# A change to a kernel

A Trainium2 kernel in raw Bass. Each change is traced through the code before it is run; then its result is given, and at the end why.

## The inputs

From the reference program:

~~~python
kernel_name = 'mk_macaron_d1_jaxref_r8_9af496'
~~~

The reference program's inputs, by name, type and shape:

~~~text
L0_attn_x: float32 [16, 256, 128]
L0_attn_W_in: float32 [256, 128]
L0_attn_conv_w: float32 [128, 1, 5]
L0_attn_conv_b: float32 [128]
L0_attn_a_param: float32 [128]
L0_attn_W_out: float32 [128, 128]
L0_attn_ln_w: float32 [128]
L0_attn_ln_b: float32 [128]
L0_ffn_router_weight: float32 [32, 128]
L0_ffn_router_bias: float32 [32]
L0_ffn_gate_w: float32 [32, 64, 128]
L0_ffn_up_w: float32 [32, 64, 128]
L0_ffn_down_w: float32 [32, 128, 64]
L0_ffn_shared_gate_w: float32 [128, 128]
L0_ffn_shared_up_w: float32 [128, 128]
L0_ffn_shared_down_w: float32 [128, 128]
~~~

## The kernel

This version passes the check below. Parts that the changes do not touch are left out, as marked.

~~~python
from contextlib import ExitStack
import concourse.bass as bass
from concourse import mybir
F32 = mybir.dt.float32
F32R = mybir.dt.float32r
ALU = mybir.AluOpType
ACT = mybir.ActivationFunctionType
AX = mybir.AxisListType
P = 128
SEQS, SEQ = 16, 256
BLK = 512
NBLK = SEQS * SEQ // BLK
TT = BLK // P
SB = BLK // SEQ
E, I = 32, 64
NPAIR = E * I // P
NT = NPAIR + 1
NG, PG = 4, E // 4
GTOP, TOP = 2, 4
SCALE = 2.5
K = 5
PADK = K // 2
EPS = 1e-5
FAR, GONE = -2.0e38, -3.0e38
LAG = 3
RING = 3
NBATCH = 14
def gate_tile(j):
    return 4 + 12 * (j // 4) + j % 4 if j < NPAIR else 52
def up_tile(j):
    return gate_tile(j) + (4 if j < NPAIR else 1)
def down_tile(j):
    return gate_tile(j) + (8 if j < NPAIR else 2)
WIN_G, WIN_V, WOUT, WROUTER = 0, 1, 2, 3
class Steps:
    def __init__(self, engine, sem, base):
        self.engine, self.sem, self.base, self.n = engine, sem, base, 0
    def done(self, instruction):
        instruction.then_inc(self.sem, 1)
        self.n += 1
    def wait(self):
        self.engine.wait_ge(self.sem, self.base + self.n)
def macaron_kernel(nc, x, W_in, conv_w, conv_b, a_param, W_out, ln_w, ln_b, router_w, router_b,
                   gate_w, up_w, down_w, sh_gate, sh_up, sh_down, out):
    x_blk = x.rearrange("a s d -> (a s) d").rearrange("(n t p) d -> n p t d", t=TT, p=P)
    out_blk = out.rearrange("a s d -> (a s) d").rearrange("(n t p) d -> n p t d", t=TT, p=P)
    with ExitStack() as ctx:
        def is_block(b, n):
            return isinstance(b, int) and b == n
        def sb(name, shape, dt=F32):
            return ctx.enter_context(nc.sbuf_tensor(name, shape, dt))
        def psum(name):
            return ctx.enter_context(nc.psum_tensor(name, [P, BLK], F32))
        def sem(name):
            return ctx.enter_context(nc.semaphore(name))
        gate_ps = [psum("gate_ps0"), psum("gate_ps1")]
        up_ps = [psum("up_ps0"), psum("up_ps1")]
        wb_ps = [psum("wb_ps0"), psum("wb_ps1")]
        down_ps = psum("down_ps")
        side = psum("side")
        side_td = side[:, :].rearrange("p (t d) -> p t d", t=TT)
        side_te = side_td[:, :, 0:E]
        raw = sb("raw", [P, NBATCH * 4, P])
        wt_hi = sb("wt_hi", [P, NBATCH * 4, P], F32R)
        wt_lo = sb("wt_lo", [P, NBATCH * 4, P], F32R)
        ident = sb("ident", [P, P])
        zeros = sb("zeros", [P, P])
        pick = sb("pick", [P, NPAIR, P], F32R)
        neg_half = sb("neg_half", [P, TT])
        eps = sb("eps", [P, TT])
        hold = sb("hold", [P, 1])
        beat_at = sb("beat_at", [P, NG, NG])
        bias_b = sb("bias_b", [P, E])
        lnw_b = sb("lnw_b", [P, P])
        lnb_b = sb("lnb_b", [P, P])
        taps = sb("taps", [P, K])
        taps_half = sb("taps_half", [P, K])
        cbias = sb("cbias", [P, 1])
        cbias_half = sb("cbias_half", [P, 1])
        a_raw = sb("a_raw", [P, 1])
        a_tanh = sb("a_tanh", [P, 1])
        ones = sb("ones", [P, BLK])
        decay = sb("decay", [P, BLK])
        silu_sb = [sb("silu_sb0", [P, BLK]), sb("silu_sb1", [P, BLK])]
        weighted = [sb("weighted0", [P, BLK]), sb("weighted1", [P, BLK])]
        hid = [sb(f"hid{n}", [P, BLK]) for n in range(RING)]
        hid_hi = [sb(f"hid_hi{n}", [P, BLK], F32R) for n in range(RING)]
        hid_lo = [sb(f"hid_lo{n}", [P, BLK], F32R) for n in range(RING)]
        LN = (1, 2, 3, 4)
        stats = {k: sb(f"stats{k}", [P, TT, 6]) for k in LN}
        meanvar = {k: sb(f"meanvar{k}", [P, TT, 2]) for k in LN}
        var_eps = {k: sb(f"var_eps{k}", [P, TT]) for k in LN}
        neg_mean = {k: sb(f"neg_mean{k}", [P, TT]) for k in LN}
        shift = {k: sb(f"shift{k}", [P, TT]) for k in LN}
        rstd = {k: sb(f"rstd{k}", [P, TT]) for k in LN}
        normed = {k: sb(f"normed{k}", [P, TT, P]) for k in LN}
        xT_hi = {k: sb(f"xT_hi{k}", [P, BLK], F32R) for k in (1, 2, 4)}
        xT_lo = {k: sb(f"xT_lo{k}", [P, BLK], F32R) for k in (1, 2, 4)}
        spare_xT = [sb("xT_hi_spare", [P, BLK], F32R), sb("xT_lo_spare", [P, BLK], F32R)]
        def spare(k, b):
            return k == 1 and is_block(b, 1) or k == 4 and is_block(b, NBLK - 1)
        def hi_of(k, b):
            return spare_xT[0][:, :] if spare(k, b) else xT_hi[k][:, :]
        def lo_of(k, b):
            return spare_xT[1][:, :] if spare(k, b) else xT_lo[k][:, :]
        x_ln = sb("x_ln", [P, TT, P])
        x_res = sb("x_res", [P, TT, P])
        x1 = sb("x1", [P, TT, P])
        x1_b = sb("x1_b", [P, TT, P])
        x2 = sb("x2", [P, TT, P])
        x2_kept = sb("x2_kept", [P, TT, P])
        x3 = sb("x3", [P, TT, P])
        ffn_sb = {k: sb(f"ffn_sb{k}", [P, BLK]) for k in (1, 4)}
        ffn_half = sb("ffn_half", [P, TT, P])
        gate_t = sb("gate_t", [P, BLK])
        val_pad = sb("val_pad", [P, SB, SEQ + 2 * PADK])
        conv = [sb("conv0", [P, SB, SEQ]), sb("conv1", [P, SB, SEQ])]
        gated = sb("gated", [P, BLK])
        y = sb("y", [P, BLK])
        y_hi = sb("y_hi", [P, BLK], F32R)
        y_lo = sb("y_lo", [P, BLK], F32R)
        res = sb("res", [P, TT, P])
        scaled = sb("scaled", [P, TT, P])
        tiny = sb("tiny", [P, TT, E])
        logit = sb("logit", [P, TT, E])
        logit_silu = sb("logit_silu", [P, TT, E])
        logit_inv = sb("logit_inv", [P, TT, E])
        score = sb("score", [P, TT, E])
        biased = sb("biased", [P, TT, E])
        hi4 = sb("hi4", [P, TT * NG, 4])
        lo4 = sb("lo4", [P, TT * NG, 4])
        hi2 = sb("hi2", [P, TT * NG, 2])
        lo2a = sb("lo2a", [P, TT * NG, 2])
        lo2b = sb("lo2b", [P, TT * NG, 2])
        lo2 = sb("lo2", [P, TT * NG, 2])
        hi1 = sb("hi1", [P, TT * NG, 1])
        lo1a = sb("lo1a", [P, TT * NG, 1])
        lo1b = sb("lo1b", [P, TT * NG, 1])
        lo1 = sb("lo1", [P, TT * NG, 1])
        gsum = sb("gsum", [P, TT, NG])
        gdiff = sb("gdiff", [P, TT, NG * NG])
        beats = sb("beats", [P, TT * NG, NG])
        grank = sb("grank", [P, TT * NG])
        gmask = sb("gmask", [P, TT * NG])
        masked0 = sb("masked0", [P, TT, E])
        masked = sb("masked", [P, TT, E + TOP])
        top8 = sb("top8", [P, TT, 8])
        replaced = sb("replaced", [P, TT, E + TOP])
        chosen = sb("chosen", [P, TT, E])
        wsum = sb("wsum", [P, TT])
        wsum_e = sb("wsum_e", [P, TT])
        winv = sb("winv", [P, TT])
        weight = sb("weight", [P, TT, E])
        w_tok = sb("w_tok", [P, TT, P], F32R)
        wT = {k: sb(f"wT{k}", [P, BLK], F32R) for k in (1, 4)}
        raw_loaded = [sem(f"raw_loaded{n}") for n in range(NBATCH)]
        vec_loaded = sem("vec_loaded")
        pool_const = sem("pool_const")
        dve_const = sem("dve_const")
        a_done = sem("a_done")
        w_transposed = sem("w_transposed")
        w_hi_done = sem("w_hi_done")
        w_lo_done = sem("w_lo_done")
        wb_ready = sem("wb_ready")
        gate_ready = sem("gate_ready")
        up_ready = sem("up_ready")
        silu_done = sem("silu_done")
        weighted_done = sem("weighted_done")
        hid_done = sem("hid_done")
        hid_hi_done = sem("hid_hi_done")
        hid_lo_done = sem("hid_lo_done")
        down_done = sem("down_done")
        ffn_copied = {k: sem(f"ffn_copied{k}") for k in (1, 4)}
        ffn_transposed = {k: sem(f"ffn_transposed{k}") for k in (1, 4)}
        ffn_added = {k: sem(f"ffn_added{k}") for k in (1, 4)}
        ln_stats = {k: sem(f"ln_stats{k}") for k in LN}
        ln_scale = {k: sem(f"ln_scale{k}") for k in LN}
        ln_normed = {k: sem(f"ln_normed{k}") for k in LN}
        xn_transposed = {k: sem(f"xn_transposed{k}") for k in (1, 2, 4)}
        xT_hi_done = {k: sem(f"xT_hi_done{k}") for k in (1, 2, 4)}
        xT_lo_done = {k: sem(f"xT_lo_done{k}") for k in (1, 2, 4)}
        logits_ready = {k: sem(f"logits_ready{k}") for k in (1, 4)}
        logit_silu_done = {k: sem(f"logit_silu_done{k}") for k in (1, 4)}
        route = {k: sem(f"route{k}") for k in (1, 4)}
        route_transposed = {k: sem(f"route_transposed{k}") for k in (1, 4)}
        wT_done = {k: sem(f"wT_done{k}") for k in (1, 4)}
        x_ln_loaded = sem("x_ln_loaded")
        x_res_loaded = sem("x_res_loaded")
        mix_gate_ready = sem("mix_gate_ready")
        mix_gate_done = sem("mix_gate_done")
        mix_val_ready = sem("mix_val_ready")
        mix_val_done = sem("mix_val_done")
        mix = sem("mix")
        first_tap_done = sem("first_tap_done")
        halved_done = sem("halved_done")
        y_hi_done = sem("y_hi_done")
        y_lo_done = sem("y_lo_done")
        mix_out_ready = sem("mix_out_ready")
        res_done = sem("res_done")
        x1_b_done = sem("x1_b_done")
        scaled_done = sem("scaled_done")
        x2_done = sem("x2_done")
        x2_kept_done = sem("x2_kept_done")
        stored = sem("stored")
        PREPARE = {"transpose 1": 1, "xT high 1": 1, "xT low 1": 1.5, "router 1": 2, "logits 1": 2.5,
                   "silu logits 1": 3, "route 1": (4.5, 5, 5.5, 6, 6.5, 8.5, 9, 9.5, 13.5, 14, 14.5)}
        CHAIN = {"copy ffn 1": 2, "transpose ffn 1": 3, "add ffn 1": 3.5, "stats 2": 4, "meanvar 2": 4,
                 "norm 2": 4, "normalise 2": 5, "add ln_b": 9, "transpose 2": 7, "xT high 2": 7,
                 "xT low 2": 7.5, "mixer gate": 9, "tanh gate": 9, "mixer value": 10, "copy value": 10,
                 "conv": (10.5, 11, 11.5, 12, 12.5, 13), "y high": 13, "y low": 13,
                 "mixer out": 15, "mixer sum": 15.5, "stats 3": 16.5}
        TAIL = {"meanvar 3": 0, "norm 3": 0, "normalise 3": 1.5, "scale 3": 2, "x2": 3, "stats 4": 3.5,
                "meanvar 4": 4, "norm 4": 4, "normalise 4": 5, "keep x2": 9, "transpose 4": 7,
                "xT high 4": 7, "xT low 4": 7.5, "router 4": 9, "logits 4": 9.5, "silu logits 4": 10,
                "route 4": (10.5, 11, 11.5, 12, 12.5, 13, 13.5, 14, 14.5, 15, 15.5)}
        OUTPUT = {"copy ffn 4": 2, "transpose ffn 4": 3, "halve ffn": 3, "add ffn 4": 6}
        NEXT = {"stats 1": 8, "meanvar 1": 8.5, "norm 1": 10, "normalise 1": 12}
        BOTH = {"copy ffn 1": 1, "transpose ffn 1": 2, "add ffn 1": 2, "stats 2": 2, "meanvar 2": 2, "norm 2": 2,
                "normalise 2": 3, "transpose 2": 4, "xT high 2": 4, "xT low 2": 4, "add ln_b": 6,
                "mixer gate": 5, "tanh gate": 5, "mixer value": 6, "copy value": 6,
                "conv": (6.5, 6.5, 7, 7, 7.5, 8), "y high": 8, "y low": 8, "mixer out": 9, "mixer sum": 9.5,
                "stats 3": 9.5, "meanvar 3": 9.5, "norm 3": 9, "normalise 3": 10, "scale 3": 9, "x2": 10.5,
                "stats 4": 10.5, "meanvar 4": 10.5, "norm 4": 10, "normalise 4": 12,
                "transpose 4": 13, "xT high 4": 13, "xT low 4": 13, "router 4": 13,
                "logits 4": 13, "silu logits 4": 13,
                "route 4": (13.5, 13.5, 14, 14.5, 15, 15.5, 15.5, 16.5, 16.5, 16.5, 16.5)}
        FIRST = {"norm 1": 0, "normalise 1": 0, "transpose 1": 3, "xT high 1": 3, "xT low 1": 3.5, "router 1": 5,
                 "logits 1": 5.5, "silu logits 1": 6,
                 "route 1": (6.5, 7, 8, 8.5, 9, 9.5, 10, 10.5, 11, 12, 13)}
        BOTH_SLOTS = NT + LAG
        AFTER_BOTH = {"stats 1": 5, "meanvar 1": 5.5, "norm 1": 7, "normalise 1": 7}
        PARTS = 11
        ROUTE = 32
        LOGITS_READ = 2
        MIX = K + 1
        block = ctx.enter_context(nc.Block())
        setup_banks = [gate_ps[0], gate_ps[1], up_ps[0], up_ps[1]]
        def setup_bank(n):
            return setup_banks[n % len(setup_banks)][:, :]
        def ffns_before(k, b):
            if k == 1:
                return 0 if is_block(b, 0) else b * 2 - 1
            return b * 2 + (1 if is_block(b, NBLK - 1) else 2)
        def first_tile(k, b):
            return ffns_before(k, b) * NT
        def first_pair(k, b):
            return ffns_before(k, b) * NPAIR
        def start_parity(k, b):
            if k == 1:
                return 0 if is_block(b, 0) else NT % 2
            return NT % 2 if is_block(b, NBLK - 1) else 0
        def ring_before(j):
            return RING if j >= RING else j + NT - max(m for m in range(NT) if m % RING == j)
        @block.sync
        def _(sp):
            def load_x_ln(b):
                if not is_block(b, 0):
                    sp.wait_ge(ln_normed[1], b)
                sp.dma_start(x_ln[:, :, :], x_blk[b]).then_inc(x_ln_loaded, 16)
            def load_x_res(b):
                if not is_block(b, 0):
                    sp.wait_ge(ffn_added[1], b)
                sp.dma_start(x_res[:, :, :], x_blk[b]).then_inc(x_res_loaded, 16)
            def store(b):
                sp.wait_ge(ffn_added[4], b + 1)
                sp.dma_start(out_blk[b], x3[:, :, :]).then_inc(stored, 16)
            load_x_ln(0)
            sp.dma_start(raw[:, WIN_G:WOUT, :], W_in.rearrange("(n p) h -> p n h", p=P))\
              .then_inc(raw_loaded[0], 16)
            sp.dma_start(raw[:, WOUT, :], W_out).then_inc(raw_loaded[0], 16)
            sp.wait_ge(dve_const, 1)
            sp.dma_start(raw[0:E, WROUTER, :], router_w).then_inc(raw_loaded[0], 16)
            gate_v = gate_w.rearrange("e i h -> (e i) h").rearrange("(n p) h -> p n h", p=P)
            up_v = up_w.rearrange("e i h -> (e i) h").rearrange("(n p) h -> p n h", p=P)
            down_v = down_w.rearrange("e h i -> h e i")
            for q in range(4):
                for n, (tile, view) in enumerate(((gate_tile, gate_v), (up_tile, up_v))):
                    sp.dma_start(raw[:, tile(4 * q):tile(4 * q) + 4, :], view[:, 4 * q:4 * q + 4, :])\
                      .then_inc(raw_loaded[1 + 3 * q + n], 16)
                dst = raw[:, down_tile(4 * q):down_tile(4 * q) + 4, :]
                sp.dma_start(dst.rearrange("p n (e i) -> p (n e) i", e=2), down_v[:, 8 * q:8 * q + 8, :])\
                  .then_inc(raw_loaded[3 + 3 * q], 16)
                if q == 0:
                    sp.dma_start(bias_b[:, :], router_b.partition_broadcast(P)).then_inc(vec_loaded, 16)
                    sp.dma_start(lnw_b[:, :], ln_w.partition_broadcast(P)).then_inc(vec_loaded, 16)
                    sp.dma_start(lnb_b[:, :], ln_b.partition_broadcast(P)).then_inc(vec_loaded, 16)
                    sp.dma_start(taps[:, :], conv_w.rearrange("d o k -> d (o k)")).then_inc(vec_loaded, 16)
                    sp.dma_start(cbias[:, :], conv_b.unsqueeze(1)).then_inc(vec_loaded, 16)
                    sp.dma_start(a_raw[:, :], a_param.unsqueeze(1)).then_inc(vec_loaded, 16)
            for n, w in enumerate((sh_gate, sh_up, sh_down)):
                sp.dma_start(raw[:, 52 + n, :], w).then_inc(raw_loaded[NBATCH - 1], 16)
            load_x_res(0)
            def step(i, first=False):
                load_x_res(i)
                load_x_ln(i + 1)
                store(i - 2)
            load_x_ln(2)
            load_x_res(1)
            with sp.Fori(2, NBLK - 1) as i:
                step(i)
            load_x_res(NBLK - 1)
            for b in range(NBLK - 3, NBLK):
                store(b)
            sp.wait_ge(stored, 16 * NBLK)
        @block.gpsimd
        def _(pool):
            def hidden_low(k, b, j):
                n = first_tile(k, b) + j
                s = j % RING
                pool.wait_ge(hid_hi_done, n + 1)
                nc.gpsimd.tensor_tensor(hid_lo[s][:, :], hid[s][:, :], hid_hi[s][:, :].bitcast(F32),
                                        ALU.subtract).then_inc(hid_lo_done, 1)
            def norm_scale(k, b):
                st = Steps(pool, ln_scale[k], b * 4)
                pool.wait_ge(ln_stats[k], b * 2 + 2)
                st.done(nc.gpsimd.tensor_tensor(neg_mean[k][:, :], zeros[:, 0:TT], meanvar[k][:, :, 0],
                                                ALU.subtract))
                st.done(nc.gpsimd.tensor_tensor(var_eps[k][:, :], meanvar[k][:, :, 1], eps[:, :], ALU.add))
                st.wait()
                st.done(nc.gpsimd.tensor_tensor(rstd[k][:, :], var_eps[k][:, :], neg_half[:, :], ALU.pow))
                st.wait()
                st.done(nc.gpsimd.tensor_tensor(shift[k][:, :], neg_mean[k][:, :], rstd[k][:, :], ALU.mult))
            def output_add(b):
                pool.wait_ge(halved_done, b + 1)
                if not is_block(b, 0):
                    pool.wait_ge(stored, b * 16)
                nc.gpsimd.tensor_tensor(x3[:, :, :], ffn_half[:, :, :], x2_kept[:, :, :], ALU.add)\
                  .then_inc(ffn_added[4], 1)
            def unit(main, steps, chain=None, tail=None, prepare=None, output=None, slots=NT, **_):
                for j in range(slots):
                    if j == steps.get("norm 3"):
                        norm_scale(3, tail)
                    if j == steps.get("scale 3"):
                        pool.wait_ge(ln_normed[3], tail + 1)
                        nc.gpsimd.tensor_tensor(scaled[:, :, :], normed[3][:, :, :],
                                                lnw_b[:, :].unsqueeze(1).broadcast_to([P, TT, P]), ALU.mult)\
                          .then_inc(scaled_done, 1)
                    if j == steps.get("add ffn 4"):
                        output_add(output)
                    if j == steps.get("norm 4"):
                        norm_scale(4, tail)
                    if j == steps.get("norm 2"):
                        norm_scale(2, chain)
                    if j == steps.get("add ln_b"):
                        bc = lnb_b[:, :].unsqueeze(1).broadcast_to([P, TT, P])
                        nc.gpsimd.tensor_tensor(x1_b[:, :, :], x1[:, :, :], bc, ALU.add).then_inc(x1_b_done, 1)
                    if j == steps.get("y low"):
                        pool.wait_ge(y_hi_done, chain + 1)
                        nc.gpsimd.tensor_tensor(y_lo[:, :], y[:, :], y_hi[:, :].bitcast(F32),
                                                ALU.subtract).then_inc(y_lo_done, 1)
                    if j == steps.get("norm 1"):
                        norm_scale(1, prepare)
                    if j < NT:
                        hidden_low(*main, j)
            const = Steps(pool, pool_const, 0)
            const.done(nc.gpsimd.memset(zeros[:, :], 0.0))
            const.done(nc.gpsimd.memset(neg_half[:, :], -0.5))
            const.done(nc.gpsimd.memset(eps[:, :], EPS))
            const.wait()
            const.done(nc.gpsimd.affine_select(out=ident[:, :], in_=zeros[:, :], fill=1.0,
                                               compare_op=ALU.not_equal, base=0,
                                               pattern=[[-1, P]], channel_multiplier=1))
            assert const.n == 4
            norm_scale(1, 0)
            const.done(nc.gpsimd.affine_select(
                out=beat_at[:, :, :], in_=zeros[:, 0:NG * NG].rearrange("p (g h) -> p g h", g=NG),
                fill=1e-37, compare_op=ALU.is_gt, base=0, pattern=[[1, NG], [-1, NG]], channel_multiplier=0))
            spread = [[-2, NPAIR], [-1, 2], [0, I]]
            as_rows = lambda t: t[:, :, :].rearrange("p n (e i) -> p n e i", e=2)
            const.done(nc.gpsimd.affine_select(out=as_rows(pick), in_=zeros[:, :].rearrange("p (e i) -> p e i", e=2).unsqueeze(1)
                                               .broadcast_to([P, NPAIR, 2, I]), fill=1.0,
                                               compare_op=ALU.not_equal, base=0,
                                               pattern=spread, channel_multiplier=1))
            const.wait()
            const.done(nc.gpsimd.affine_select(out=as_rows(pick), in_=as_rows(pick).bitcast(F32), fill=1.0,
                                               compare_op=ALU.not_equal, base=-E,
                                               pattern=spread, channel_multiplier=1))
            assert const.n == 7
            pool.wait_ge(vec_loaded, 16 * 6)
            unit((1, 0), FIRST, prepare=1)
            unit((1, 1), {**BOTH, **AFTER_BOTH}, before=(1, 0), chain=0, tail=0, prepare=2, slots=BOTH_SLOTS)
            unit((4, 0), {**CHAIN, **PREPARE}, chain=1, prepare=2)
            with pool.Fori(2, NBLK - 1) as i:
                unit((1, i), {**TAIL, **OUTPUT, **NEXT}, before=(4, i - 2), output=i - 2, tail=i - 1, prepare=i + 1)
                unit((4, i - 1), {**CHAIN, **PREPARE}, before=(1, i), chain=i, prepare=i + 1)
            unit((1, NBLK - 1), {**TAIL, **OUTPUT}, before=(4, NBLK - 3), output=NBLK - 3, tail=NBLK - 2)
            unit((4, NBLK - 2), BOTH, before=(1, NBLK - 1), chain=NBLK - 1, tail=NBLK - 1,
                 slots=BOTH_SLOTS)
            unit((4, NBLK - 1), {**OUTPUT, "keep x2": 9}, output=NBLK - 2, tail=NBLK - 1)
            output_add(NBLK - 1)
        @block.scalar
        def _(act):
            def weight_high(n):
                act.wait_ge(w_transposed, n + 1)
                nc.scalar.activation(wt_hi[:, 4 * n:4 * n + 4, :].rearrange("p n c -> p (n c)"),
                                     setup_bank(n), ACT.Copy).then_inc(w_hi_done, 1)
            def silu_tile(k, b, j):
                n = first_tile(k, b) + j
                s = (start_parity(k, b) + j) % 2
                act.wait_ge(gate_ready, n + 1)
                if not (isinstance(n, int) and n < 2):
                    act.wait_ge(hid_done, n - 1)
                nc.scalar.activation(silu_sb[s][:, :], gate_ps[s][:, :], ACT.Silu).then_inc(silu_done, 1)
            def hidden_high(k, b, j):
                n = first_tile(k, b) + j
                s = j % RING
                act.wait_ge(hid_done, n + 1)
                last = n - ring_before(j)
                if not (isinstance(last, int) and last < 0):
                    act.wait_ge(down_done, last + 1)
                nc.scalar.activation(hid_hi[s][:, :], hid[s][:, :], ACT.Copy).then_inc(hid_hi_done, 1)
            def ffn_copy(k, b):
                act.wait_ge(down_done, first_tile(k, b) + NT)
                nc.scalar.activation(ffn_sb[k][:, :], down_ps[:, :], ACT.Copy).then_inc(ffn_copied[k], 1)
            def halve_ffn(b):
                act.wait_ge(ffn_transposed[4], b + 1)
                if not is_block(b, 0):
                    act.wait_ge(ffn_added[4], b)
                nc.scalar.activation(ffn_half[:, :, :], side_td, ACT.Copy, scale=0.5).then_inc(halved_done, 1)
            def xT_high(k, b):
                act.wait_ge(xn_transposed[k], b + 1)
                nc.scalar.activation(hi_of(k, b), side[:, :], ACT.Copy).then_inc(xT_hi_done[k], 1)
            def silu_logits(k, b):
                act.wait_ge(route[k], b * ROUTE + 2)
                nc.scalar.activation(logit_silu[:, :, :], logit[:, :, :], ACT.Silu)\
                  .then_inc(logit_silu_done[k], 1)
            def wT_copy(k, b):
                act.wait_ge(route_transposed[k], b + 1)
                nc.scalar.activation(wT[k][:, :], side[:, :], ACT.Copy).then_inc(wT_done[k], 1)
            def normalise(k, b, src):
                act.wait_ge(ln_scale[k], b * 4 + 4)
                for t in range(TT):
                    last = nc.scalar.activation(normed[k][:, t, :], src[:, t, :], ACT.Identity,
                                                bias=shift[k][:, t:t + 1], scale=rstd[k][:, t:t + 1])
                last.then_inc(ln_normed[k], 1)
            def unit(main, steps, before=None, chain=None, tail=None, prepare=None,
                     output=None, slots=NT):
                for j in range(slots):
# ... lines 439 to 444 left out
                    if 0 < j <= NT:
                        hidden_high(*main, j - 1)
                    if j == steps.get("copy ffn 4"):
                        ffn_copy(4, output)
                    if j == steps.get("halve ffn"):
                        halve_ffn(output)
                    if j == steps.get("normalise 1"):
                        normalise(1, prepare, x_ln)
                    if j == steps.get("xT high 1"):
                        xT_high(1, prepare)
                    if j == steps.get("copy ffn 1"):
                        ffn_copy(1, chain)
                    if j == steps.get("silu logits 1"):
                        silu_logits(1, prepare)
                    if j == steps.get("normalise 2"):
                        normalise(2, chain, x1)
                    if j == steps.get("xT high 2"):
                        xT_high(2, chain)
                    if j == steps.get("tanh gate"):
                        act.wait_ge(mix_gate_ready, chain + 1)
                        nc.scalar.activation(gate_t[:, :], side[:, :], ACT.Tanh, scale=0.5)\
                          .then_inc(mix_gate_done, 1)
                    if j == steps.get("copy value"):
                        act.wait_ge(mix_val_ready, chain + 1)
                        nc.scalar.activation(val_pad[:, :, PADK:PADK + SEQ],
# ... lines 470 to 472 left out
                        if not is_block(chain, 0):
                            act.wait_ge(mix, chain * MIX)
                        nc.scalar.activation(conv[0][:, :, :], val_pad[:, :, 0:SEQ], ACT.Identity,
                                             bias=cbias_half[:, 0:1], scale=taps_half[:, 0:1])\
                          .then_inc(first_tap_done, 1)
                    if j == steps.get("y high"):
                        act.wait_ge(mix, chain * MIX + MIX)
                        nc.scalar.activation(y_hi[:, :], y[:, :], ACT.Copy).then_inc(y_hi_done, 1)
                    if j == steps.get("normalise 4"):
                        normalise(4, tail, x2)
                    if j == steps.get("keep x2"):
                        if not is_block(tail, 0):
                            act.wait_ge(ffn_added[4], tail)
                        nc.scalar.activation(x2_kept[:, :, :], x2[:, :, :], ACT.Copy).then_inc(x2_kept_done, 1)
                    if j == steps.get("xT high 4"):
                        xT_high(4, tail)
                    if j == steps.get("silu logits 4"):
# ... lines 490 to 492 left out
            for n in range(NBATCH):
                weight_high(n)
                if n == 0:
                    normalise(1, 0, x_ln)
                if n == 1:
                    xT_high(1, 0)
# ... lines 499 to 505 left out
            unit((1, 0), FIRST, prepare=1)
            unit((1, 1), {**BOTH, **AFTER_BOTH, "keep x2": 15}, before=(1, 0), chain=0, tail=0, prepare=2, slots=BOTH_SLOTS)
            unit((4, 0), {**CHAIN, **PREPARE}, chain=1, prepare=2)
            with act.Fori(2, NBLK - 1) as i:
# ... lines 510 to 519 left out
        def _(dve):
            V = nc.vector
            def weight_low(n):
                dve.wait_ge(w_hi_done, n + 1)
                V.tensor_tensor(wt_lo[:, 4 * n:4 * n + 4, :].rearrange("p n c -> p (n c)"), setup_bank(n),
                                wt_hi[:, 4 * n:4 * n + 4, :].rearrange("p n c -> p (n c)").bitcast(F32),
                                ALU.subtract).then_inc(w_lo_done, 1)
            def weigh_tile(k, b, j):
                n = first_tile(k, b) + j
                s = (start_parity(k, b) + j) % 2
                dve.wait_ge(silu_done, n + 1)
                dve.wait_ge(wb_ready, first_pair(k, b) + j + 1)
                V.tensor_tensor(weighted[s][:, :], silu_sb[s][:, :], wb_ps[j % 2][:, :], ALU.mult)\
                 .then_inc(weighted_done, 1)
# ... lines 534 to 546 left out
            def norm_stats(k, src):
                for t in range(TT):
                    last = V.bn_stats(stats[k][:, t, :], src[:, t, :])
                last.then_inc(ln_stats[k], 1)
            def norm_meanvar(k, b):
                dve.wait_ge(ln_stats[k], b * 2 + 1)
                V.memset(hold[:, :], 0.0)
                for t in range(TT):
                    last = V.bn_aggr(meanvar[k][:, t, :], stats[k][:, t, :])
                last.then_inc(ln_stats[k], 1)
            def xT_low(k, b):
                dve.wait_ge(xT_hi_done[k], b + 1)
                V.tensor_tensor(lo_of(k, b), side[:, :], hi_of(k, b).bitcast(F32), ALU.subtract)\
                 .then_inc(xT_lo_done[k], 1)
            def route_logits(k, b, st):
                dve.wait_ge(logits_ready[k], b + 1)
                st.done(V.tensor_scalar(tiny[:, :, :], side_te, -1e-9, 1e-8, ALU.is_ge, ALU.mult))
                st.wait()
                st.done(V.tensor_tensor(logit[:, :, :], tiny[:, :, :], side_te, ALU.add))
                st.wait()
                st.done(V.reciprocal(logit_inv[:, :, :], logit[:, :, :]))
                st.wait()
# ... lines 569 to 656 left out
            def conv_tap(i, st, t):
                src = val_pad[:, :, t:t + SEQ]
                if t == 1:
                    dve.wait_ge(first_tap_done, i + 1)
                else:
                    st.wait()
                st.done(V.scalar_tensor_tensor(conv[t % 2][:, :, :], src, taps_half[:, t:t + 1],
                                               conv[(t + 1) % 2][:, :, :], ALU.mult, ALU.add))
            def gate_value(i, st):
                dve.wait_ge(mix_gate_done, i + 1)
                st.wait()
                st.done(V.scalar_tensor_tensor(gated[:, :].rearrange("p (s t) -> p s t", s=SB),
                                               gate_t[:, :].rearrange("p (s t) -> p s t", s=SB), 1.0,
                                               conv[(K - 1) % 2][:, :, :], ALU.add, ALU.mult))
            def recur(i, st):
                st.wait()
                if not is_block(i, 0):
                    dve.wait_ge(y_lo_done, i)
                st.done(V.tensor_tensor_scan(y[:, :], decay[:, :], gated[:, :], 0.0, ALU.mult, ALU.add))
                assert st.n == MIX
            def beside(at, steps, st1, st4, mx, chain, tail, prepare, output):
                if at == steps.get("xT low 2"):
                    xT_low(2, chain)
                if at == steps.get("mixer sum"):
                    dve.wait_ge(mix_out_ready, chain + 1)
                    V.tensor_tensor(res[:, :, :], side_td, normed[2][:, :, :], ALU.add).then_inc(res_done, 1)
                if at == steps.get("stats 3"):
                    dve.wait_ge(res_done, chain + 1)
                    norm_stats(3, res)
                if at == steps.get("normalise 3"):
                    dve.wait_ge(ln_scale[3], tail * 4 + 4)
                    for t in range(TT):
# ... lines 689 to 691 left out
                if at == steps.get("x2"):
# ... lines 693 to 696 left out
                    V.tensor_tensor(x2[:, :, :], scaled[:, :, :], x1_b[:, :, :], ALU.add).then_inc(x2_done, 1)
                if at == steps.get("stats 4"):
                    dve.wait_ge(x2_done, tail + 1)
                    norm_stats(4, x2)
                if at == steps.get("xT low 4"):
                    xT_low(4, tail)
                if at == steps.get("logits 4"):
                    route_logits(4, tail, st4)
                for part in range(PARTS):
                    if "route 4" in steps and at == steps["route 4"][part]:
                        route_part(4, tail, st4, part)
                if at == steps.get("xT low 1"):
                    xT_low(1, prepare)
                if at == steps.get("logits 1"):
                    route_logits(1, prepare, st1)
                if at == steps.get("add ffn 1"):
                    dve.wait_ge(x_res_loaded, chain * 16 + 16)
                    dve.wait_ge(ffn_transposed[1], chain + 1)
                    V.scalar_tensor_tensor(x1[:, :, :], side_td, 0.5, x_res[:, :, :], ALU.mult, ALU.add)\
                     .then_inc(ffn_added[1], 1)
                if at == steps.get("stats 2"):
                    dve.wait_ge(ffn_added[1], chain + 1)
                    norm_stats(2, x1)
                for part in range(PARTS):
                    if "route 1" in steps and at == steps["route 1"][part]:
                        route_part(1, prepare, st1, part)
                if "conv" in steps:
                    for t in range(1, K):
                        if at == steps["conv"][t - 1]:
                            conv_tap(chain, mx, t)
                    if at == steps["conv"][K - 1]:
                        gate_value(chain, mx)
                    if at == steps["conv"][K]:
                        recur(chain, mx)
                if at == steps.get("stats 1"):
                    dve.wait_ge(x_ln_loaded, prepare * 16 + 16)
                    norm_stats(1, x_ln)
                for k, b in ((1, prepare), (2, chain), (3, chain if tail is None else tail), (4, tail)):
                    if at == steps.get(f"meanvar {k}"):
                        norm_meanvar(k, b)
            def unit(main, steps, chain=None, tail=None, prepare=None, output=None, slots=NT, **_):
                st1 = Steps(dve, route[1], prepare * ROUTE) if "route 1" in steps else None
                st4 = Steps(dve, route[4], tail * ROUTE) if "route 4" in steps else None
                mx = Steps(dve, mix, chain * MIX) if "conv" in steps else None
                for j in range(slots):
                    if j < NPAIR:
                        weigh_tile(*main, j)
                    beside(j, steps, st1, st4, mx, chain, tail, prepare, output)
                    if j < NT:
                        hidden_tile(*main, j)
                    beside(j + 0.5, steps, st1, st4, mx, chain, tail, prepare, output)
# ... lines 748 to 780 left out
            unit((1, 0), FIRST, prepare=1)
            unit((1, 1), {**BOTH, **AFTER_BOTH}, before=(1, 0), chain=0, tail=0, prepare=2, slots=BOTH_SLOTS)
            unit((4, 0), {**CHAIN, **PREPARE}, chain=1, prepare=2)
            with dve.Fori(2, NBLK - 1) as i:
# ... lines 785 to 791 left out
        def _(pe):
            def product(dst, w, moving_hi, moving_lo, w_lo, start, stop):
                nc.tensor.matmul(dst, w, moving_hi, start=start, stop=False)
                nc.tensor.matmul(dst, w, moving_lo, start=False, stop=False)
                return nc.tensor.matmul(dst, w_lo, moving_hi, start=False, stop=stop)
            def weights(n):
                pe.wait_ge(raw_loaded[n], {0: 48, NBATCH - 1: 48}.get(n, 16))
                if n >= len(setup_banks):
                    pe.wait_ge(w_lo_done, n - len(setup_banks) + 1)
                for t in range(4):
                    if 4 * n + t <= down_tile(NPAIR):
                        last = nc.tensor.transpose(setup_bank(n)[:, t * P:(t + 1) * P], raw[:, 4 * n + t, :],
                                                   ident[:, :])
                    else:
                        last = nc.tensor.transpose(setup_bank(n)[:, t * P:(t + 1) * P], raw[:, WROUTER, :],
                                                   ident[:, :])
                last.then_inc(w_transposed, 1)
            def spread_weights(k, b, j):
                r = first_pair(k, b) + j
                if not (isinstance(r, int) and r < 2):
                    pe.wait_ge(weighted_done, r - 1)
                nc.tensor.matmul(wb_ps[j % 2][:, :], pick[:, j, :], wT[k][:, :], start=True, stop=True)\
                  .then_inc(wb_ready, 1)
# ... lines 815 to 853 left out
            def transpose4(src, done):
                for t in range(TT):
                    last = nc.tensor.transpose(side[:, t * P:(t + 1) * P], src(t), ident[:, :])
                last.then_inc(done, 1)
            def transpose_norm(k, b):
                pe.wait_ge(ln_normed[k], b + 1)
                transpose4(lambda t: normed[k][:, t, :], xn_transposed[k])
            def transpose_ffn(k, b):
                pe.wait_ge(ffn_copied[k], b + 1)
                transpose4(lambda t: ffn_sb[k][:, t * P:(t + 1) * P], ffn_transposed[k])
            def router(k, b):
                pe.wait_ge(xT_lo_done[k], b + 1)
                w_hi, w_lo = wt_hi[:, WROUTER, 0:E], wt_lo[:, WROUTER, 0:E]
                for t in range(TT):
                    rows = slice(t * P, (t + 1) * P)
                    x_hi, x_lo = hi_of(k, b)[:, rows], lo_of(k, b)[:, rows]
                    nc.tensor.matmul(side_te[:, t, :], x_hi, w_hi, start=True, stop=False)
                    nc.tensor.matmul(side_te[:, t, :], x_hi, w_lo, start=False, stop=False)
                    last = nc.tensor.matmul(side_te[:, t, :], x_lo, w_hi, start=False, stop=True)
                last.then_inc(logits_ready[k], 1)
            def transpose_route(k, b):
                pe.wait_ge(route[k], b * ROUTE + ROUTE)
                transpose4(lambda t: w_tok[:, t, :].bitcast(F32), route_transposed[k])
            def mixer_out(b):
                for t in range(TT):
                    rows = slice(t * P, (t + 1) * P)
                    nc.tensor.matmul(side[:, rows], y_hi[:, rows], wt_hi[:, WOUT, :], start=True, stop=False)
                    nc.tensor.matmul(side[:, rows], y_hi[:, rows], wt_lo[:, WOUT, :], start=False, stop=False)
                    last = nc.tensor.matmul(side[:, rows], y_lo[:, rows], wt_hi[:, WOUT, :],
                                            start=False, stop=True)
                last.then_inc(mix_out_ready, 1)
            def unit(main, steps, free, before=None, chain=None, tail=None, prepare=None,
                     output=None, slots=NT):
                pe.wait_ge(xT_lo_done[main[0]], main[1] + 1)
                for j in range(slots):
# ... lines 889 to 897 left out
                    if LAG <= j < NT + LAG:
                        down(*main, j - LAG)
                    if j == steps.get("mixer out"):
                        pe.wait_ge(*free["mixer out"])
                        pe.wait_ge(y_lo_done, chain + 1)
                        mixer_out(chain)
# ... lines 904 to 919 left out
                    if j == steps.get("transpose 2"):
                        pe.wait_ge(ffn_added[1], chain + 1)
                        transpose_norm(2, chain)
                    if j == steps.get("mixer gate"):
                        pe.wait_ge(xT_lo_done[2], chain + 1)
                        product(side[:, :], wt_hi[:, WIN_G, :], xT_hi[2][:, :], xT_lo[2][:, :], wt_lo[:, WIN_G, :],
                                True, True).then_inc(mix_gate_ready, 1)
                    if j == steps.get("mixer value"):
                        pe.wait_ge(mix_gate_done, chain + 1)
                        product(side[:, :], wt_hi[:, WIN_V, :], xT_hi[2][:, :], xT_lo[2][:, :], wt_lo[:, WIN_V, :],
                                True, True).then_inc(mix_val_ready, 1)
            def free_first(i):
                return {"weights": (res_done, i), "transpose ffn 4": (wT_done[1], i + 1),
                        "transpose 4": (halved_done, i - 1)}
            def free_second(i):
                return {"mixer out": (mix_val_done, i + 1), "transpose 1": (wT_done[4], i),
                        "transpose ffn 1": (route[1], (i + 1) * ROUTE + LOGITS_READ)}
            pe.wait_ge(pool_const, 4)
# ... lines 938 to 948 left out
            unit((1, 0), FIRST, {"transpose 1": (wT_done[1], 1)}, prepare=1)
            unit((1, 1), {**BOTH, **AFTER_BOTH}, {"transpose ffn 1": (wT_done[1], 2), "mixer out": (mix_val_done, 1),
                                "transpose 4": (res_done, 1)}, before=(1, 0), chain=0, tail=0, prepare=2, slots=BOTH_SLOTS)
            unit((4, 0), {**CHAIN, **PREPARE}, free_second(1), chain=1, prepare=2)
# ... lines 953 to 955 left out
            unit((1, NBLK - 1), {**TAIL, **OUTPUT}, free_first(NBLK - 1), before=(4, NBLK - 3), output=NBLK - 3,
                 tail=NBLK - 2)
            unit((4, NBLK - 2), BOTH, {"transpose ffn 1": (wT_done[4], NBLK - 1), "mixer out": (mix_val_done, NBLK),
                                       "transpose 4": (res_done, NBLK)},
                 before=(1, NBLK - 1), chain=NBLK - 1, tail=NBLK - 1, slots=BOTH_SLOTS)
# ... lines 961 to 964 left out
_INS = ["L0_attn_x", "L0_attn_W_in", "L0_attn_conv_w", "L0_attn_conv_b", "L0_attn_a_param", "L0_attn_W_out",
        "L0_attn_ln_w", "L0_attn_ln_b", "L0_ffn_router_weight", "L0_ffn_router_bias", "L0_ffn_gate_w",
        "L0_ffn_up_w", "L0_ffn_down_w", "L0_ffn_shared_gate_w", "L0_ffn_shared_up_w", "L0_ffn_shared_down_w"]
def kernel(**inputs):
# ... lines 969 to 973 left out
    for name in _INS:
        a = np.ascontiguousarray(inputs[name])
        arrays[f"in_{name}"] = a
        args.append(nc.dram_tensor(f"in_{name}", a.shape, mybir.dt.from_np(a.dtype), kind="ExternalInput").ap())
    shape = arrays["in_L0_attn_x"].shape
    out = nc.dram_tensor("out_x", shape, F32, kind="ExternalOutput").ap()
# ... lines 980 to 983 left out
~~~

## The check

Each version is built for the chip and then run in the instruction-level simulator with its race detector on. The run must end, and the outputs must be finite and agree with the reference within bounds. A version can fail by a data race, a semaphore race, a deadlock, NaN or inf, wrong values, a read of memory that it has not written, or a refusal by the build. The simulator fills memory that was never written with NaN and refuses most reads of bytes that still belong to an earlier tile. The race detector takes semaphore waits and drains, with what follows from them, as order. Queue order serves between TensorE's matmuls and transposes, except in the row-tile case below; on another engine it does not order a compute instruction's write after an earlier compute instruction's read, whatever the distance. It also counts as data races, when nothing orders them, two engines on one PSUM bank and 32-partition quadrant, reads included; two matmuls from different row tiles of one tiling mode into one bank and quadrant; and two Pool instructions in which different Q7 cores both read or both write the same 16 partitions, the cores being counted from each operand's start partition. A wait on an engine's compute instruction covers its earlier compute instructions. Most reads of SBUF or PSUM bytes last written under another tensor's name are refused, padding included.

## Change 1, to the kernel above

~~~diff
--- before.py
+++ after.py
@@ -228,7 +228,7 @@
                  "logits 1": 5.5, "silu logits 1": 6,
                  "route 1": (6.5, 7, 8, 8.5, 9, 9.5, 10, 10.5, 11, 12, 13)}
         BOTH_SLOTS = NT + LAG
-        AFTER_BOTH = {"stats 1": 5, "meanvar 1": 5.5, "norm 1": 7, "normalise 1": 7}
+        AFTER_BOTH = {"stats 1": 3, "meanvar 1": 3.5, "norm 1": 6, "normalise 1": 6}
         PARTS = 11
         ROUTE = 32
         LOGITS_READ = 2
~~~

### Trace

1. The diff has one hunk, the `AFTER_BOTH` dictionary. "stats 1" moves from slot 5 to 3 and "meanvar 1" from 5.5 to 3.5, both on Vector. "norm 1" on Pool and "normalise 1" on Scalar move from 7 to 6. Touched: `x_ln`, `stats[1]`, `meanvar[1]`, `hold`, `neg_mean/var_eps/rstd/shift[1]`, `normed[1]`, and semaphores `x_ln_loaded`, `ln_stats[1]`, `ln_scale[1]`, `ln_normed[1]`. No PSUM bank and no shape changes.

2. Where it is used: only `unit((1, 1), {**BOTH, **AFTER_BOTH}, ... prepare=2, slots=BOTH_SLOTS)`. BOTH has none of these four keys, so nothing else is overridden. All four still run once, so every count stays the same: `ln_stats[1]` 4 to 6, `ln_scale[1]` 8 to 12, `ln_normed[1]` 2 to 3.

3. Is the input of block 2 there at slot 3? Vector runs `dve.wait_ge(x_ln_loaded, prepare * 16 + 16)`, which is 48. `load_x_ln(2)` waits for `ln_normed[1]` to reach 2. Scalar produces that at slot 0 of unit (1,0), by `"normalise 1": 0`. Ahead of it on the sync queue stand only setup loads, one of which waits for `dve_const`. The load needs nothing from unit (1,1), so the wait at 48 cannot close a cycle. The load of block 1 is not among the printed sync lines and may be in a left-out part; the diff does not move it.

4. Does Vector overwrite `stats[1]` while its own earlier `bn_aggr` for block 1 still reads it? Queue order would not serve. That `bn_aggr` raised `ln_stats[1]` to 4. Pool's `norm_scale(1, 1)` waited for 4 and brought `ln_scale[1]` to 8. Scalar normalised (`ln_normed[1]` 2), PE transposed, Scalar did `xT_high(1, 1)`, and Vector waited in `xT_low(1, 1)` at slot 3.5 of unit (1,0). The new slot 3 is in the following unit. The same chain covers Pool's read of `meanvar[1]`.

5. Vector read after write: `norm_meanvar` has `dve.wait_ge(ln_stats[k], b * 2 + 1)`, value 5 for b=2. `norm_stats` increments on its last `bn_stats` and a wait on it covers the earlier ones. At 3.5 that value is already queued.

6. `V.memset(hold[:, :], 0.0)` now falls at 3.5, after the one of "meanvar 2" at 2 instead of at 5.5. `hold` has no reader in the printed lines, and both writes are on Vector. Between them lies the wait for `ln_stats[1]` at 5, an increment by a later Vector instruction than the first memset, so that memset is covered. Later comes "meanvar 3" at 9.5, behind a similar wait on `ln_stats[3]`.

7. Pool at slot 6: `add ln_b` is issued first, then `norm_scale(1, 2)` waits for `ln_stats[1]` at 6, from Vector slot 3.5. Does it overwrite `rstd[1]` or `shift[1]` under Scalar's block 1 read? Vector's increment to 6 follows `xT_low(1, 1)`, which follows Scalar's `xT_high`, which follows that normalise. Pool's own reads of `neg_mean[1]` and `var_eps[1]` come before `ln_scale[1]` at 8, in the same chain. Inside, `st.wait()` at 10 and 11 orders pow and mult.

8. Deadlock between Scalar and Pool at slot 6? Scalar's `normalise(1, 2)` waits for `ln_scale[1]` at 12. Pool reaches norm 1 only after `hidden_low` of tile 5, which needs `hid_hi_done` for tile 5. Scalar issues `hidden_high(*main, j - 1)`, tile 5, in slot 6 before "normalise 1". Pool's `hidden_low` of tile 6 comes after norm 1. No cycle.

9. Does normalise 1 in front of "copy value" in slot 6 block anything? "tanh gate" is at 5, already issued. Pool's norm 1 needs Vector only up to 3.5, before conv at 6.5 which needs `first_tap_done`. So Vector's later wait on Scalar is not in the loop. Lines 439 to 444, `hidden_tile` and `down` are left out, but hold no moved step.

10. `normed[1]` write: its last reader is PE `transpose_norm(1, 1)`, and Scalar waited `xn_transposed[1]` at 2 in `xT_high(1, 1)`. Next reader is "transpose 1" in unit (4,0), behind `ln_normed[1]` at 3. `x_ln` is refilled for block 3 only after that same 3; Scalar's normalise follows Vector's statistics through `ln_scale[1]`, so both readers are done.

11. Weighing: values do not depend on the slot, and every moved step keeps its waits. The riskiest access is Vector's earlier write of `stats[1]`/`meanvar[1]`, closed by `dve.wait_ge(xT_hi_done[k], b + 1)` in unit (1,0). The tightest wait, Scalar's in slot 6, is closed by `hidden_high` standing before it. The forecast is a pass.

Verdict before the run: it passes the check (chance of passing: 94 in 100).

### Result

The version passed the check.

## Why change 1 passed

A near version deadlocked:

~~~text
DeadlockException: Deadlock detected!
simulate(): machine quiescent with 57 timeline(s) still parked — deadlock:
  core 0 I-214: parked on SemWait { wait: SyncWait { sync_type: semaphore, id: 176, ant_name: Some("y_hi_done"), wait_mode: sem_ge_imm, wait_value: Some(1), wait_reg: None }, receive_overhead_ns: 35 }
  core 0 I-2273: parked on SemWait { wait: SyncWait { sync_type: semaphore, id: 124, ant_name: Some("silu_done"), wait_mode: sem_ge_imm, wait_value: Some(26), wait_reg: None }, receive_overhead_ns: 11 }
[cut]
~~~

From that version to this one:

~~~diff
--- before.py
+++ after.py
@@ -218,6 +218,6 @@
         BOTH = {"copy ffn 1": 1, "transpose ffn 1": 2, "add ffn 1": 2, "stats 2": 2, "meanvar 2": 2, "norm 2": 2,
                 "normalise 2": 3, "transpose 2": 4, "xT high 2": 4, "xT low 2": 4, "add ln_b": 6,
-                "mixer gate": 5, "tanh gate": 5, "mixer value": 5, "copy value": 5,
-                "conv": (5.5, 6, 6.5, 6.5, 7, 7), "y high": 7, "y low": 7, "mixer out": 8, "mixer sum": 9.5,
+                "mixer gate": 5, "tanh gate": 5, "mixer value": 6, "copy value": 6,
+                "conv": (6.5, 6.5, 7, 7, 7.5, 8), "y high": 8, "y low": 8, "mixer out": 9, "mixer sum": 9.5,
                 "stats 3": 9.5, "meanvar 3": 9.5, "norm 3": 9, "normalise 3": 10, "scale 3": 9, "x2": 10.5,
                 "stats 4": 10.5, "meanvar 4": 10.5, "norm 4": 10, "normalise 4": 12,
@@ -229,5 +229,5 @@
                  "route 1": (6.5, 7, 8, 8.5, 9, 9.5, 10, 10.5, 11, 12, 13)}
         BOTH_SLOTS = NT + LAG
-        AFTER_BOTH = {"stats 1": 5, "meanvar 1": 5.5, "norm 1": 7, "normalise 1": 7}
+        AFTER_BOTH = {"stats 1": 3, "meanvar 1": 3.5, "norm 1": 6, "normalise 1": 6}
         PARTS = 11
         ROUTE = 32
~~~

The place most easily broken is the order of Pool and Scalar around "norm 1", "normalise 1", "y high" and "y low" in `unit((1, 1), ...)`. Within one slot, Pool's code issues "y low" before `norm_scale(1, prepare)`, while Scalar's issues "normalise 1" before "y high".

The near version put all four in slot 7. Pool then sat at `pool.wait_ge(y_hi_done, chain + 1)`, value 1. Scalar sat at `act.wait_ge(ln_scale[k], b * 4 + 4)`, value 12, ahead of the instruction that raises `y_hi_done`. Pool's pow and mult, which bring `ln_scale[1]` to 12, stood behind Pool's wait.

The message prints the `y_hi_done` wait at 1. Its `silu_done` wait at 26 is likely Vector's `weigh_tile` for tile 8 of that unit (17 + 8 + 1 = 26), left waiting because Scalar never left slot 7. The `ln_scale[1]` wait is not in the uncut part.

Here `"norm 1": 6, "normalise 1": 6` precede `"y high": 8, "y low": 8` on both queues. The kernel before the change had 7 against 8, also safe. By the code, either hunk alone breaks this cycle. The kernel before the change is the near version with the first hunk alone, and it passed; the second hunk alone was not run. The rule comes from the code: two in-order queues must not each wait for something behind the other's wait.

On a chip. No chip run of this version is shown, and a pass in the simulator leaves that open.

The trace in hindsight. The forecast was right. Steps 7 and 8 carried most of it: the counts 6, 10, 11 and 12 recount correctly, and `hidden_high` before "normalise 1" does keep slot 6 open. The near version's cycle, "y low" against "norm 1", was never examined, so step 11's ranking leaves out the placement that really deadlocks. Step 9 is false in "needs Vector only up to 3.5": the `hidden_low` of tile 5 ahead of norm 1 also needs Vector's hidden tile 5, in slot 5, still before conv at 6.5. Step 3 left the load of block 1 open; the pass settles that the wait at 48 is met. Step 4 relied on block 1's statistics calls, which stand in left-out lines, inferring them from the counts.

To carry over. When slot numbers of cross-engine steps are moved, compare the issue order inside a shared slot on each engine: a consumer placed ahead of an unrelated producer on one queue can close a cycle with the opposite order on the other.
